# A change to a kernel

A Trainium2 kernel in Tile for eight cores. Each change is traced through the code before it is run; then its result is given, and at the end why.

## The inputs

From the reference program:

~~~python
kernel_name = 'mk_xattn_ffn_d1_seqx_r8_a8bc39'
~~~

The reference program's inputs, by name, type and shape, before any split over the cores:

~~~text
x: bfloat16 [8, 128, 256]
ctx_2048: bfloat16 [8, 128, 256]
L0_xattn_Wh: bfloat16 [2, 128, 128]
L0_xattn_wg_w: bfloat16 [256, 256]
L0_xattn_wo_w: bfloat16 [256, 256]
L0_xattn_gn_gamma: bfloat16 [256]
L0_xattn_gn_beta: bfloat16 [256]
L0_ffn_gate_w: bfloat16 [64, 256]
L0_ffn_w_gate_up: bfloat16 [64, 352, 256]
L0_ffn_w_down: bfloat16 [64, 256, 176]
L0_ffn_ws_gate_up: bfloat16 [704, 256]
L0_ffn_ws_down: bfloat16 [256, 352]
~~~

## The kernel

This version passes the check below.

~~~python
import numpy as np
import concourse.bass as bass
from concourse import mybir
BF = mybir.dt.bfloat16
F32 = mybir.dt.float32
ACTF = mybir.ActivationFunctionType
ALU = mybir.AluOpType
AX = mybir.AxisListType
CORES = ("core_a", "core_b", "hbm")
B, S, D, HD, H = 8, 128, 256, 128, 2
SL = 16
FF = 176
SLOTS = 32
def input_shard_spec():
    return {
        "x": (None, CORES, None),
        "L0_ffn_w_gate_up": (CORES, None, None),
        "L0_ffn_w_down": (CORES, None, None),
    }
def _mask_table():
    gam = 1.0 - 2.0 ** (-5.0 - np.arange(H, dtype=np.float64))
    idx = np.arange(S, dtype=np.float64)
    expo = idx[None, :] - idx[:, None]
    d = np.where(expo[None] <= 0, gam[:, None, None] ** expo[None], 0.0)
    dn = d / np.sqrt(d.sum(-1))[:, None, :] / np.sqrt(float(HD))
    m = dn.transpose(2, 0, 1)
    m = m.reshape(S, H, 8, SL).transpose(2, 0, 1, 3).reshape(8 * S, 1, H * SL)
    return np.concatenate([m, -m], axis=1).astype(np.float32)
ET = mybir.EngineType
def kernel(tc, ins, outs):
    nc = tc.nc
    with tc.sbuf_pool(name="sb", bufs=1) as sb, tc.psum_pool(name="ps", bufs=7) as ps, tc.psum_pool(name="psc", bufs=1) as psc:
        with tc.manual_schedule():
            _kernel(nc, tc, ins, outs, sb, ps, psc)
def _kernel(nc, tc, ins, outs, sb, ps, psc):
    out = outs[0]
    x_d, ctx_d = ins["x"], ins["ctx_2048"]
    wh_d, wg_d, wo_d = ins["L0_xattn_Wh"], ins["L0_xattn_wg_w"], ins["L0_xattn_wo_w"]
    gam_d, bet_d = ins["L0_xattn_gn_gamma"], ins["L0_xattn_gn_beta"]
    gate_d = ins["L0_ffn_gate_w"]
    wgu_d, wdn_d = ins["L0_ffn_w_gate_up"], ins["L0_ffn_w_down"]
    wsgu_d, wsdn_d = ins["L0_ffn_ws_gate_up"], ins["L0_ffn_ws_down"]
    mask_d = nc.inline_tensor(_mask_table(), name="decay_mask")
    V, A, P, SP = nc.vector, nc.scalar, nc.gpsimd, nc.sync
    mm = nc.tensor.matmul
    tp = nc.tensor.transpose
    def T(shape, dt, name):
        return sb.tile(shape, dt, name=name)
    def psf(name):
        return ps.tile([128, 512], F32, name=name, tag="bank")
    def psb(name):
        return ps.tile([128, 1024], BF, name=name, tag="bank")
    def cp(eng, dst, src):
        (A.copy if eng == "A" else V.tensor_copy)(dst, src)
    xall = T([128, 8, D], BF, "xall")
    rall = T([128, 8, 8], BF, "rall")
    z = T([128, 4, 2, 2, D], BF, "z")
    fin = T([128, B, D], BF, "fin")
    xs = T([128, D], BF, "xs")
    kn = T([128, B, D], BF, "kn")
    wh = T([128, H, HD], BF, "wh")
    wg = T([128, 2, D], BF, "wg")
    wo = T([128, 2, D], BF, "wo")
    gat2 = T([128, D], BF, "gat2")
    maskt = T([128, 2, H * SL], F32, "maskt")
    na = T([128, 8, D], BF, "na")
    nb = T([128, 8, D], BF, "nb")
    ncc = T([128, 8, D], BF, "ncc")
    dn = T([128, 8, 2, FF], BF, "dn")
    wsn = T([88, 8, D], BF, "wsn")
    wsd = T([128, 2, 352], BF, "wsd")
    gb = T([128, 2, 2], BF, "gb")
    ident = T([128, 128], BF, "ident")
    ones = T([128, 128], BF, "ones")
    A.dma_start(out=wh[:], in_=wh_d[:, :, :].rearrange("h d e -> d h e"))
    SP.dma_start(out=xs[:], in_=x_d[:, :, :].rearrange("b s d -> (b s) d"))
    A.dma_start(out=kn[:, 0:4], in_=ctx_d[0:4].rearrange("b t d -> t b d"))
    SP.dma_start(out=kn[:, 4:8], in_=ctx_d[4:8].rearrange("b t d -> t b d"))
    V.memset(ones[:], 1.0)
    P.affine_select(ident[:], ones[:], pattern=[[-1, 128]], compare_op=ALU.is_equal, fill=0.0, base=0, channel_multiplier=1)
    with nc.allow_non_contiguous_dma(reason="512 scalars"):
        P.dma_start(out=gb[:, 0], in_=gam_d[:].rearrange("(c p) -> p c", p=128))
        P.dma_start(out=gb[:, 1], in_=bet_d[:].rearrange("(c p) -> p c", p=128))
    V.memset(ncc[32:64], 0.0)
    pid = nc.sync.partition_id()
    SP.dma_start(out=wg[:], in_=wg_d[:, :].rearrange("(c p) n -> p c n", p=128))
    SP.dma_start(out=maskt[:], in_=mask_d[bass.ds(pid * 128, 128), :, :])
    SP.dma_start(out=wo[:], in_=wo_d[:, :].rearrange("(c p) n -> p c n", p=128))
    SP.dma_start(out=gat2[:], in_=gate_d[:, :].unsqueeze(0).to_broadcast([2, 64, D]))
    SP.dma_start(out=na[:], in_=wgu_d[:, 0:128, :].rearrange("e f h -> f e h"))
    SP.dma_start(out=nb[:], in_=wgu_d[:, FF:FF + 128, :].rearrange("e f h -> f e h"))
    SP.dma_start(out=wsn[:], in_=wsgu_d[:, :].rearrange("(c p) h -> p c h", p=88))
    SP.dma_start(out=ncc[0:48], in_=wgu_d[:, 128:FF, :].rearrange("e f h -> f e h"))
    SP.dma_start(out=ncc[64:112], in_=wgu_d[:, FF + 128:2 * FF, :].rearrange("e f h -> f e h"))
    SP.dma_start(out=dn[:], in_=wdn_d[:, :, :].rearrange("e (p t) f -> p e t f", t=2))
    SP.dma_start(out=wsd[:], in_=wsdn_d[:, :].rearrange("(p t) f -> p t f", t=2))
    lt = T([128, 128], BF, "lt")
    iot = T([128, SLOTS, 16], BF, "iot")
    zer = T([128, HD], BF, "zer")
    slot = T([128, 2], F32, "slot")
    sidx = T([128, 2], mybir.dt.int32, "sidx")
    vone = T([128, 1], BF, "vone")
    eps = T([128, 1], F32, "eps")
    dum = T([128, 1], F32, "dum")
    V.memset(vone[:], 1.0 / D)
    eps3 = T([128, 1], F32, "eps3")
    mhalf = T([128, 1], F32, "mhalf")
    ebase = T([128, 64], F32, "ebase")
    V.memset(eps[:], 1e-5)
    V.memset(eps3[:], 1e-3)
    V.memset(mhalf[:], -0.5)
    V.memset(ebase[:], float(np.e))
    V.memset(zer[:], 0.0)
    A.activation(dum[:], eps[:], ACTF.Silu)
    P.iota(sidx[:], pattern=[[0, 2]], base=0, channel_multiplier=1)
    a1s = [T([112, 512], BF, f"a1_{q}") for q in range(4)]
    gbf = T([128, 2], F32, "gbf")
    cctx = tc.collective(replica_groups=[list(range(8))], shared_outs=[xall[:], rall[:], z[:], fin[:]], sems=9)
    cc = cctx.__enter__()
    pc = psc.tile([128, 512], F32, name="p_c")
    def warm(n):
        for _ in range(n):
            mm(pc[:, 0:128], ones[:], ones[:], start=True, stop=True)
    wgt = T([128, 8, 2, 384], BF, "wgt")
    wd0 = T([128, 8, D], BF, "wd0")
    wd1 = T([112, 8, D], BF, "wd1")
    wst = T([128, 2, 8, 88], BF, "wst")
    wsdt = T([88, 4, D], BF, "wsdt")
    def p_gu(src, n, lo, c, g):
        def go(eng):
            pp = psb(f"p_gu{lo}_{c}{g}")
            for i in range(4):
                tp(pp[:, i * n:(i + 1) * n], src[0:n, 4 * g + i, c * 128:(c + 1) * 128], ident[0:n, 0:n])
            cp(eng, wgt[:, 4 * g:4 * g + 4, c, lo:lo + n], pp[:, 0:4 * n].rearrange("p (e f) -> p e f", e=4))
        return go
    def p_dn(q, k):
        def go(eng):
            pp = psb(f"p_dn{q}{k}")
            lo, n, dst = (0, 128, wd0) if k == 0 else (64, 112, wd1)
            for i in range(4):
                tp(pp[0:n, i * 128:(i + 1) * 128], dn[:, 2 * q + i // 2, i % 2, lo:lo + n], ident[:])
            cp(eng, dst[:, 2 * q:2 * q + 2], pp[0:n, 0:512].rearrange("p (e f) -> p e f", e=2))
        return go
    def p_ws(c, g):
        def go(eng):
            pp = psb(f"p_ws{c}{g}")
            for i in range(4):
                tp(pp[:, i * 88:(i + 1) * 88], wsn[:, 4 * g + i, c * 128:(c + 1) * 128], ident[0:88, 0:88])
            cp(eng, wst[:, c, 4 * g:4 * g + 4], pp[:, 0:352].rearrange("p (i f) -> p i f", i=4))
        return go
    def p_wsd(g):
        def go(eng):
            pp = psb(f"p_wsd{g}")
            for i in range(4):
                tp(pp[0:88, i * 128:(i + 1) * 128], wsd[:, i % 2, (2 * g + i // 2) * 88:(2 * g + i // 2 + 1) * 88], ident[:])
            cp(eng, wsdt[:, 2 * g:2 * g + 2], pp[0:88, 0:512].rearrange("p (i f) -> p i f", i=2))
        return go
    prep = [p_gu(na, 128, 0, c, 0) for c in range(2)]
    prep += [p_gu(nb, 128, 128, c, 0) for c in range(2)]
    prep += [p_gu(na, 128, 0, c, 1) for c in range(2)]
    prep += [p_gu(ncc, 112, 256, c, 0) for c in range(2)]
    prep += [p_ws(c, g) for g in range(2) for c in range(2)]
    prep += [p_dn(0, k) for k in range(2)]
    prep += [p_gu(nb, 128, 128, c, 1) for c in range(2)]
    prep += [p_gu(ncc, 112, 256, c, 1) for c in range(2)]
    prep += [p_wsd(g) for g in range(2)]
    prep += [p_dn(q, k) for q in range(1, 4) for k in range(2)]
    def fill(engs):
        for e in engs:
            if prep:
                prep.pop(0)(e)
    def rstd(name, src, e):
        t = T([128, 1], F32, name)
        P.tensor_tensor(t[:], src, e[:], op=ALU.add)
        P.tensor_tensor(t[:], t[:], mhalf[:], op=ALU.pow)
        return t
    def ksplit(q):
        pk = psb(f"p_kt{q}")
        for i in range(4):
            tp(pk[:, i * 128:(i + 1) * 128], kn[:, 2 * q + i // 2, (i % 2) * 128:(i % 2 + 1) * 128], ident[:])
        return pk
    kt = T([128, B, H, 128], BF, "kt")
    def kcopy(eng, q, pk):
        cp(eng, kt[:, 2 * q:2 * q + 2], pk[:, 0:512].rearrange("p (b h t) -> p b h t", b=2, h=2))
    warm(26)
    p0 = psb("p_wht")
    for h in range(H):
        tp(p0[:, h * 128:(h + 1) * 128], wh[:, h], ident[:])
    warm(4)
    wht = T([128, H, HD], BF, "wht")
    A.copy(wht[:], p0[:, 0:256].rearrange("p (h e) -> p h e", h=2))
    st = T([128, 6], F32, "ln1_st")
    V.bn_stats(st[:], xs[:])
    mv = T([128, 2], F32, "ln1_mv")
    V.bn_aggr(mv[:], st[:])
    r = rstd("ln1_r", mv[:, 1:2], eps)
    P.iota(iot[:], pattern=[[1, SLOTS], [0, 16]], base=1, channel_multiplier=0, allow_small_or_imprecise_dtypes=True)
    rs = T([128, H], F32, "rs")
    V.tensor_reduce(rs[:], wh[:], axis=AX.X, op=ALU.add)
    xn = T([128, D], BF, "xn")
    V.tensor_scalar(xn[:], xs[:], mv[:, 0:1], r[:], op0=ALU.subtract, op1=ALU.mult)
    nrs = T([128, H], F32, "nrs")
    V.tensor_single_scalar(nrs[:], rs[:], -1.0 / D, op=ALU.mult)
    p1 = psf("p_g")
    for h in range(H):
        mm(p1[:, h * 128:(h + 1) * 128], wht[:, h], wht[:, h], start=True, stop=True)
    p2 = psb("p_xt")
    for h in range(H):
        tp(p2[:, h * 128:(h + 1) * 128], xn[:, h * 128:(h + 1) * 128], ident[:])
    xt = T([128, H, 128], BF, "xt")
    V.tensor_copy(xt[:], p2[:, 0:256].rearrange("p (h e) -> p h e", h=2))
    wc = T([128, H, D], BF, "wc")
    def wcen(eng, h, g):
        eng.tensor_scalar(wc[:, h, g * HD:(g + 1) * HD], wh[:, h] if g == h else zer[:], nrs[:, h:h + 1], None, op0=ALU.add)
    wcen(P, 0, 0)
    wcen(P, 0, 1)
    P.tensor_copy(gbf[:], gb[:, 0])
    gm = T([128, H, HD], BF, "gm")
    A.copy(gm[:], p1[:, 0:256].rearrange("p (h e) -> p h e", h=2))
    pk0, pk1 = ksplit(0), ksplit(1)
    kcopy("A", 0, pk0)
    kcopy("V", 1, pk1)
    p3 = psf("p_u")
    for h in range(H):
        mm(p3[:, h * 128:(h + 1) * 128], gm[:, h], xt[:, h], start=True, stop=True)
    pk2 = ksplit(2)
    u = T([128, H, 128], BF, "u")
    V.tensor_copy(u[:], p3[:, 0:256].rearrange("p (h e) -> p h e", h=2))
    pk3 = ksplit(3)
    kcopy("A", 2, pk2)
    kcopy("V", 3, pk3)
    p7 = psf("p_w")
    for n in range(2):
        for c in range(2):
            mm(p7[:, n * 128:(n + 1) * 128], wg[:, c, n * 128:(n + 1) * 128], xt[:, c], start=(c == 0), stop=(c == 1))
    warm(3)
    p4 = psf("p_s")
    for h in range(H):
        for b in range(B):
            mm(p4[:, h * SL:(h + 1) * SL], kt[:, b, h], u[:, h, b * SL:(b + 1) * SL], start=(b == 0), stop=(b == B - 1))
    warm(5)
    wcen(V, 1, 0)
    am = T([128, 2, H * SL], F32, "am")
    V.tensor_tensor(am[:], p4[:, 0:H * SL].unsqueeze(1).to_broadcast([128, 2, H * SL]), maskt[:], op=ALU.mult)
    at = T([128, H * SL], BF, "at")
    V.scalar_tensor_tensor(at[:], am[:, 0], 1.0, am[:, 1], op0=ALU.max, op1=ALU.max)
    wr = T([128, 2, 128], BF, "wr")
    A.activation(wr[:], p7[:, 0:256].rearrange("p (n t) -> p n t", n=2), ACTF.Relu)
    wog = T([128, 2, D], BF, "wog")
    wob = T([128, 2, D], BF, "wob")
    for n in range(2):
        A.activation(wog[:, n], wo[:, n], ACTF.Copy, scale=gbf[:, n:n + 1])
    for n in range(2):
        P.tensor_scalar(wob[:, n], wo[:, n], gb[:, 1, n:n + 1], None, op0=ALU.mult)
    wcen(V, 1, 1)
    gsum = T([128, 1], F32, "gsum")
    V.tensor_reduce(gsum[:], gat2[:], axis=AX.X, op=ALU.add)
    p5 = psf("p_z")
    for h in range(H):
        for b in range(B):
            mm(p5[:, h * 128 + b * SL:h * 128 + (b + 1) * SL], kn[:, b, h * 128:(h + 1) * 128], at[:, h * SL:(h + 1) * SL], start=True, stop=True)
    zt = T([128, H, 128], BF, "zt")
    A.copy(zt[:, 1], p5[:, 128:256])
    V.tensor_copy(zt[:, 0], p5[:, 0:128])
    gmean = T([128, 1], F32, "gmean")
    V.tensor_single_scalar(gmean[:], gsum[:], 1.0 / D, op=ALU.mult)
    gcen = T([128, D], F32, "gcen")
    V.tensor_scalar(gcen[:], gat2[:], gmean[:], None, op0=ALU.subtract)
    ghl = T([128, D], BF, "ghl")
    P.tensor_copy(ghl[:], gcen[:])
    P.tensor_tensor(ghl[64:128], gcen[64:128], ghl[64:128], op=ALU.subtract)
    fill("A")
    p6 = psf("p_o")
    for n in range(2):
        for h in range(H):
            mm(p6[:, n * 128:(n + 1) * 128], wc[:, h, n * 128:(n + 1) * 128], zt[:, h], start=(h == 0), stop=(h == 1))
    p6v = p6[:, 0:256].rearrange("p (n t) -> p n t", n=2)
    yt = T([128, 2, 128], BF, "yt")
    V.tensor_tensor(yt[:], p6v, wr[:], op=ALU.mult)
    sq = T([128, 2, 128], BF, "sq")
    A.activation(sq[:], p6v, ACTF.Square)
    pr = psf("p_wb")
    for c in range(2):
        mm(pr[:, 0:D], wr[:, c], wob[:, c], start=(c == 0), stop=(c == 1))
    fill("A")
    xr = T([128, D], F32, "xr")
    V.tensor_tensor(xr[:], pr[:, 0:D], xs[:], op=ALU.add)
    p8 = psf("p_wo")
    for c in range(2):
        mm(p8[:, 0:D], yt[:, c], wog[:, c], start=(c == 0), stop=(c == 1))
    pv = psf("p_var")
    for c in range(2):
        mm(pv[:, 0:1], sq[:, c], vone[:], start=(c == 0), stop=(c == 1))
    vo = T([128, 1], F32, "gn_v")
    V.tensor_copy(vo[:], pv[:, 0:1])
    ro = rstd("gn_r", vo[:], eps3)
    pg = psb("p_gt")
    for c in range(2):
        tp(pg[:, c * 128:(c + 1) * 128], ghl[:, c * 128:(c + 1) * 128], ident[:])
    gt = T([128, 2, 2, 64], BF, "gt")
    A.copy(gt[:], pg[:, 0:256].rearrange("p (c k e) -> p c k e", c=2, k=2))
    fill("A")
    x1 = T([128, D], BF, "x1")
    V.scalar_tensor_tensor(x1[:], p8[:, 0:D], ro[:], xr[:], op0=ALU.mult, op1=ALU.add)
    px = psb("p_x1t")
    for c in range(2):
        tp(px[:, c * 128:(c + 1) * 128], x1[:, c * 128:(c + 1) * 128], ident[:])
    fill("A")
    x1t = T([128, 2, 128], BF, "x1t")
    V.tensor_copy(x1t[:], px[:, 0:256].rearrange("p (c t) -> p c t", c=2))
    st2 = T([128, 6], F32, "ln2_st")
    V.bn_stats(st2[:], x1[:])
    mv2 = T([128, 2], F32, "ln2_mv")
    V.bn_aggr(mv2[:], st2[:])
    r2 = rstd("ln2_r", mv2[:, 1:2], eps)
    P.affine_select(lt[:], ones[:], pattern=[[1, 128]], compare_op=ALU.is_gt, fill=0.0, base=0, channel_multiplier=-1)
    x2 = T([128, D], BF, "x2")
    V.tensor_scalar(x2[:], x1[:], mv2[:, 0:1], r2[:], op0=ALU.subtract, op1=ALU.mult)
    inc = cc.remote_dma_broadcast_einops(xall[:], x2[:], remote_sem=cc.sems[0], repeat="R p f -> S p R f")
    cc.wait_inc(cc.sems[0], inc, acquire=[xall[:]])
    pl = psf("p_lg")
    for c in range(2):
        for k in range(2):
            mm(pl[:, 0:64], x1t[:, c], gt[:, c, k], start=(c == 0 and k == 0), stop=(c == 1 and k == 1))
    fill("AA")
    lg = pl[:, 0:64]
    m8 = T([128, 8], F32, "m8")
    V.max(out=m8[:], in_=lg)
    msk = T([128, 64], BF, "msk")
    V.tensor_scalar(msk[:], lg, m8[:, 5:6], None, op0=ALU.is_ge)
    prk = psf("p_rk")
    mm(prk[:, 0:64], lt[:], msk[:], start=True, stop=True)
    eln = T([128, 64], F32, "eln")
    V.tensor_scalar(eln[:], lg, m8[:, 0:1], r2[:], op0=ALU.subtract, op1=ALU.mult)
    r1 = T([128, 64], BF, "r1")
    V.scalar_tensor_tensor(r1[:], prk[:, 0:64], 1.0, msk[:], op0=ALU.add, op1=ALU.mult)
    inc = cc.remote_dma_broadcast_einops(rall[:], r1[:], remote_sem=cc.sems[1], rearrange="R p (S e) -> S p R e")
    cc.wait_inc(cc.sems[1], inc, acquire=[rall[:]])
    ex = T([128, 64], F32, "ex")
    P.tensor_tensor(ex[:], ebase[:], eln[:], op=ALU.pow)
    pz = psb("p_x2t")
    for c in range(2):
        tp(pz[:, c * 128:(c + 1) * 128], x2[:, c * 128:(c + 1) * 128], ident[:])
    r1e = T([128, 8, 8, 16], BF, "r1e")
    wre = T([128, 8, 8, 16], BF, "wre")
    P.tensor_copy(r1e[:], r1[:].rearrange("p (r e) -> p e r", r=8).unsqueeze(3).to_broadcast([128, 8, 8, 16]))
    x2t = T([128, 2, 128], BF, "x2t")
    V.tensor_copy(x2t[:], pz[:, 0:256].rearrange("p (c t) -> p c t", c=2))
    fill("VAV")
    esum = T([128, 1], F32, "esum")
    V.tensor_reduce(esum[:], ex[:], axis=AX.X, op=ALU.add)
    exm = T([128, 64], F32, "exm")
    s6 = T([128, 1], F32, "s6")
    V.scalar_tensor_tensor(exm[:], ex[:], 1.0, msk[:], op0=ALU.mult, op1=ALU.mult, accum_out=s6[:])
    den = T([128, 1], F32, "den")
    V.scalar_tensor_tensor(den[:], esum[:], 1e-20, s6[:], op0=ALU.mult, op1=ALU.add)
    rden = T([128, 1], F32, "rden")
    V.reciprocal(rden[:], den[:])
    wts = T([128, 8, 8], BF, "wts")
    V.tensor_scalar(wts[:].rearrange("p e r -> p r e"), exm[:].rearrange("p (r e) -> p r e", r=8), rden[:], None, op0=ALU.mult)
    P.tensor_copy(wre[:], wts[:].unsqueeze(3).to_broadcast([128, 8, 8, 16]))
    for q in range(4):
        P.memset(a1s[q][:], 0.0)
    V.tensor_single_scalar(sidx[:], sidx[:], 15, op=ALU.bitwise_and)
    V.tensor_single_scalar(slot[:, 0:1], sidx[:, 0:1], 1.0, op=ALU.add)
    V.tensor_single_scalar(slot[:, 1:2], sidx[:, 1:2], 17.0, op=ALU.add)
    fill("AVAVA")
    pd = T([128, 4, SLOTS, 8, 2], BF, "pd")
    xd = T([128, 2, 4, 8, 2, 2, 16], BF, "xd")
    y = T([128, 4, 2, 2, D], BF, "y")
    acts = {}
    def onehot(q):
        V.tensor_tensor(pd[:, q], rall[:, :, 2 * q:2 * q + 2].unsqueeze(1).to_broadcast([128, SLOTS, 8, 2]),
                        iot[:].rearrange("p j (s e) -> p j s e", e=2), op=ALU.is_equal)
    def dispatch(q, engs):
        for c in range(2):
            pq = psf(f"p_xd{q}{c}")
            for s in range(8):
                mm(pq[:, s * 64:(s + 1) * 64], xall[:, s, c * 128:(c + 1) * 128], pd[:, q, :, s].rearrange("p j e -> p e j"), start=True, stop=True)
            cp(engs[c], xd[:, c, q].rearrange("p s e h j -> p (s e h j)"), pq[:])
    def gateup(q):
        g0, tl, u0 = psf(f"p_g0{q}"), psf(f"p_tl{q}"), psf(f"p_u0{q}")
        for dst, lo, n in ((g0, 0, 128), (tl, 256, 112), (u0, 128, 128)):
            for k in range(2):
                for c in range(2):
                    mm(dst[0:n, k * 256:(k + 1) * 256], wgt[:, 2 * q + k, c, lo:lo + n],
                       xd[:, c, q, :, k].rearrange("p s h j -> p h s j"), start=(c == 0), stop=(c == 1))
        s0 = T([128, 512], BF, f"s0_{q}")
        s1 = T([48, 512], BF, f"s1_{q}")
        a0 = T([128, 512], BF, f"a0_{q}")
        a1 = a1s[q]
        A.activation(s0[:], g0[:], ACTF.Silu)
        A.activation(s1[:], tl[0:48, :], ACTF.Silu)
        V.tensor_tensor(a1[64:112, :], tl[64:112, :], s1[:], op=ALU.mult)
        V.tensor_tensor(a0[:], u0[:], s0[:], op=ALU.mult)
        acts[q] = (a0, a1)
    def send(q, k0, k1, sem):
        inc = cc.remote_dma_broadcast_einops(z[:, q, k0:k1].rearrange("p k h d -> p (k h d)"), y[:, q, k0:k1].rearrange("p k h d -> p (k h d)"),
                                             remote_sem=sem, rearrange="R (S p) f -> S (R p) f")
        cc.wait_inc(sem, inc, acquire=[z[:, q, k0:k1]])
    def down(q, last=False):
        a0, a1 = acts[q]
        for k in range(2):
            e = 2 * q + k
            py = psf(f"p_y{e}")
            for hf in range(2):
                cols = slice(k * 256 + hf * 128, k * 256 + (hf + 1) * 128)
                mm(py[:, hf * 256:(hf + 1) * 256], a0[:, cols], wd0[:, e], start=True, stop=False)
                mm(py[:, hf * 256:(hf + 1) * 256], a1[:, cols], wd1[:, e], start=False, stop=True)
            if last:
                A.copy(y[:, q, k, 0], py[:, 0:256])
                V.tensor_copy(y[:, q, k, 1], py[:, 256:512])
                send(q, k, k + 1, cc.sems[2 + q + k])
            else:
                cp("V" if k == 0 else "A", y[:, q, k], py[:].rearrange("p (h d) -> p h d", h=2))
        if not last:
            send(q, 0, 2, cc.sems[2 + q])
    pwt = T([128, 8, 2, 128], BF, "pwt")
    def combine(q, last):
        for k in range(2):
            for hf in range(2):
                mm(pc[:, 0:D], pwt[:, 2 * q + k, hf], z[:, q, k, hf], start=False, stop=(last and k == 1 and hf == 1))
    sg, su = psf("p_sg"), psf("p_su")
    for dst, o in ((sg, 0), (su, 4)):
        for i in range(4):
            for c in range(2):
                mm(dst[0:88, i * 128:(i + 1) * 128], wst[:, c, o + i], x2t[:, c], start=(c == 0), stop=(c == 1))
    ssil = T([88, 4, 128], BF, "ssil")
    A.activation(ssil[:], sg[0:88, :].rearrange("p (i t) -> p i t", i=4), ACTF.Silu)
    sact = T([88, 4, 128], BF, "sact")
    V.tensor_tensor(sact[:], su[0:88, :].rearrange("p (i t) -> p i t", i=4), ssil[:], op=ALU.mult)
    pr1, pwv = psb("p_r1t"), psb("p_wtt")
    for e in range(8):
        tp(pr1[:, e * 128:(e + 1) * 128], r1e[:, e].rearrange("p r j -> p (r j)"), ident[:])
    r1t = T([128, 8, 128], BF, "r1t")
    wtt = T([128, 8, 128], BF, "wtt")
    po = T([128, 2, 8, 128], BF, "po")
    onehot(0)
    dispatch(0, "AV")
    for q in range(1, 4):
        onehot(q)
    dispatch(1, "AV")
    V.tensor_copy(r1t[:], pr1[:].rearrange("p (e t) -> p e t", e=8))
    gateup(0)
    for e in range(8):
        tp(pwv[:, e * 128:(e + 1) * 128], wre[:, e].rearrange("p r j -> p (r j)"), ident[:])
    A.copy(wtt[:], pwv[:].rearrange("p (e t) -> p e t", e=8))
    for hf in range(2):
        V.tensor_scalar(po[:, hf], r1t[:], slot[:, hf:hf + 1], None, op0=ALU.is_equal)
        P.tensor_tensor(pwt[:, :, hf], po[:, hf], wtt[:], op=ALU.mult)
    fill("AVAVAV")
    gateup(1)
    dispatch(2, "AA")
    fill("AV")
    for i in range(4):
        mm(pc[:, 0:D], sact[:, i], wsdt[:, i], start=(i == 0), stop=False)
    down(0)
    gateup(2)
    dispatch(3, "AA")
    fill("AVAV")
    down(1)
    gateup(3)
    down(2)
    down(3, True)
    for q in range(4):
        combine(q, q == 3)
    fo = T([128, D], BF, "fo")
    V.tensor_tensor(fo[:].rearrange("p (k t) -> p t k", t=2), pc[:, 0:D].rearrange("p (t k) -> p t k", t=2),
                    x1[:].rearrange("p (k t) -> p t k", t=2), op=ALU.add)
    for h in range(2):
        inc = cc.remote_dma_broadcast_einops(fin[:, 4 * h:4 * h + 4], fo[64 * h:64 * h + 64], remote_sem=cc.sems[7 + h],
                                             repeat="R (b s) f -> S (R s) b f", sizes={"s": SL})
        cc.wait_inc(cc.sems[7 + h], inc, acquire=[fin[:, 4 * h:4 * h + 4]])
    cctx.__exit__(None, None, None)
    for h in range(2):
        (SP, A)[h].dma_start(out=out[4 * h:4 * h + 4].rearrange("b p d -> p b d"), in_=fin[:, 4 * h:4 * h + 4])
~~~

## The check

Each version is built for the chip and then run in the instruction-level simulator with its race detector on. The run must end, and the outputs must be finite and agree with the reference within bounds. A version can fail by a data race, a semaphore race, a deadlock, NaN or inf, wrong values, a read of memory that it has not written, or a refusal by the build. The simulator fills memory that was never written with NaN and refuses most reads of bytes that still belong to an earlier tile. Tile gives a tile its slot at its first write; tiles of one tag take their slots in the order in which the code first writes them, while other ready work may be reordered; a deadlock over slots is found when the kernel is built.

## Change 1, to the kernel above

~~~diff
--- before.py
+++ after.py
@@ -104,14 +104,10 @@
     dum = T([128, 1], F32, "dum")
     V.memset(vone[:], 1.0 / D)
     eps3 = T([128, 1], F32, "eps3")
-    mhalf = T([128, 1], F32, "mhalf")
-    ebase = T([128, 64], F32, "ebase")
     V.memset(eps[:], 1e-5)
     V.memset(eps3[:], 1e-3)
-    V.memset(mhalf[:], -0.5)
-    V.memset(ebase[:], float(np.e))
     V.memset(zer[:], 0.0)
-    A.activation(dum[:], eps[:], ACTF.Silu)
+    A.activation(dum[:], eps[:], ACTF.Abs_reciprocal_sqrt)
     P.iota(sidx[:], pattern=[[0, 2]], base=0, channel_multiplier=1)
     a1s = [T([112, 512], BF, f"a1_{q}") for q in range(4)]
     gbf = T([128, 2], F32, "gbf")
@@ -171,8 +167,7 @@
                 prep.pop(0)(e)
     def rstd(name, src, e):
         t = T([128, 1], F32, name)
-        P.tensor_tensor(t[:], src, e[:], op=ALU.add)
-        P.tensor_tensor(t[:], t[:], mhalf[:], op=ALU.pow)
+        A.activation(t[:], src, ACTF.Abs_reciprocal_sqrt, bias=e[:], scale=1.0)
         return t
     def ksplit(q):
         pk = psb(f"p_kt{q}")
@@ -188,12 +183,12 @@
         tp(p0[:, h * 128:(h + 1) * 128], wh[:, h], ident[:])
     warm(4)
     wht = T([128, H, HD], BF, "wht")
-    A.copy(wht[:], p0[:, 0:256].rearrange("p (h e) -> p h e", h=2))
     st = T([128, 6], F32, "ln1_st")
     V.bn_stats(st[:], xs[:])
     mv = T([128, 2], F32, "ln1_mv")
     V.bn_aggr(mv[:], st[:])
     r = rstd("ln1_r", mv[:, 1:2], eps)
+    A.copy(wht[:], p0[:, 0:256].rearrange("p (h e) -> p h e", h=2))
     P.iota(iot[:], pattern=[[1, SLOTS], [0, 16]], base=1, channel_multiplier=0, allow_small_or_imprecise_dtypes=True)
     rs = T([128, H], F32, "rs")
     V.tensor_reduce(rs[:], wh[:], axis=AX.X, op=ALU.add)
@@ -255,13 +250,13 @@
     wcen(V, 1, 1)
     gsum = T([128, 1], F32, "gsum")
     V.tensor_reduce(gsum[:], gat2[:], axis=AX.X, op=ALU.add)
-    p5 = psf("p_z")
+    p5 = [psf(f"p_z{h}") for h in range(H)]
     for h in range(H):
         for b in range(B):
-            mm(p5[:, h * 128 + b * SL:h * 128 + (b + 1) * SL], kn[:, b, h * 128:(h + 1) * 128], at[:, h * SL:(h + 1) * SL], start=True, stop=True)
+            mm(p5[h][:, b * SL:(b + 1) * SL], kn[:, b, h * 128:(h + 1) * 128], at[:, h * SL:(h + 1) * SL], start=True, stop=True)
     zt = T([128, H, 128], BF, "zt")
-    A.copy(zt[:, 1], p5[:, 128:256])
-    V.tensor_copy(zt[:, 0], p5[:, 0:128])
+    A.copy(zt[:, 1], p5[1][:, 0:128])
+    V.tensor_copy(zt[:, 0], p5[0][:, 0:128])
     gmean = T([128, 1], F32, "gmean")
     V.tensor_single_scalar(gmean[:], gsum[:], 1.0 / D, op=ALU.mult)
     gcen = T([128, D], F32, "gcen")
@@ -270,44 +265,44 @@
     P.tensor_copy(ghl[:], gcen[:])
     P.tensor_tensor(ghl[64:128], gcen[64:128], ghl[64:128], op=ALU.subtract)
     fill("A")
-    p6 = psf("p_o")
-    for n in range(2):
-        for h in range(H):
-            mm(p6[:, n * 128:(n + 1) * 128], wc[:, h, n * 128:(n + 1) * 128], zt[:, h], start=(h == 0), stop=(h == 1))
-    p6v = p6[:, 0:256].rearrange("p (n t) -> p n t", n=2)
+    p6 = [psf(f"p_o{i}") for i in range(2)]
+    for i in range(2):
+        for n in range(2):
+            for h in range(H):
+                mm(p6[i][:, n * 128:(n + 1) * 128], wc[:, h, n * 128:(n + 1) * 128], zt[:, h], start=(h == 0), stop=(h == 1))
+    p6v = [p[:, 0:256].rearrange("p (n t) -> p n t", n=2) for p in p6]
     yt = T([128, 2, 128], BF, "yt")
-    V.tensor_tensor(yt[:], p6v, wr[:], op=ALU.mult)
+    V.tensor_tensor(yt[:], p6v[0], wr[:], op=ALU.mult)
     sq = T([128, 2, 128], BF, "sq")
-    A.activation(sq[:], p6v, ACTF.Square)
+    A.activation(sq[:], p6v[1], ACTF.Square)
     pr = psf("p_wb")
     for c in range(2):
         mm(pr[:, 0:D], wr[:, c], wob[:, c], start=(c == 0), stop=(c == 1))
-    fill("A")
     xr = T([128, D], F32, "xr")
     V.tensor_tensor(xr[:], pr[:, 0:D], xs[:], op=ALU.add)
+    warm(2)
+    pv = psf("p_var")
+    for c in range(2):
+        mm(pv[:, 0:1], sq[:, c], vone[:], start=(c == 0), stop=(c == 1))
     p8 = psf("p_wo")
     for c in range(2):
         mm(p8[:, 0:D], yt[:, c], wog[:, c], start=(c == 0), stop=(c == 1))
-    pv = psf("p_var")
-    for c in range(2):
-        mm(pv[:, 0:1], sq[:, c], vone[:], start=(c == 0), stop=(c == 1))
-    vo = T([128, 1], F32, "gn_v")
-    V.tensor_copy(vo[:], pv[:, 0:1])
-    ro = rstd("gn_r", vo[:], eps3)
+    ro = rstd("gn_r", pv[:, 0:1], eps3)
     pg = psb("p_gt")
     for c in range(2):
         tp(pg[:, c * 128:(c + 1) * 128], ghl[:, c * 128:(c + 1) * 128], ident[:])
     gt = T([128, 2, 2, 64], BF, "gt")
-    A.copy(gt[:], pg[:, 0:256].rearrange("p (c k e) -> p c k e", c=2, k=2))
     fill("A")
+    warm(4)
     x1 = T([128, D], BF, "x1")
     V.scalar_tensor_tensor(x1[:], p8[:, 0:D], ro[:], xr[:], op0=ALU.mult, op1=ALU.add)
     px = psb("p_x1t")
     for c in range(2):
         tp(px[:, c * 128:(c + 1) * 128], x1[:, c * 128:(c + 1) * 128], ident[:])
-    fill("A")
+    A.copy(gt[:], pg[:, 0:256].rearrange("p (c k e) -> p c k e", c=2, k=2))
     x1t = T([128, 2, 128], BF, "x1t")
-    V.tensor_copy(x1t[:], px[:, 0:256].rearrange("p (c t) -> p c t", c=2))
+    A.copy(x1t[:], px[:, 0:256].rearrange("p (c t) -> p c t", c=2))
+    warm(4)
     st2 = T([128, 6], F32, "ln2_st")
     V.bn_stats(st2[:], x1[:])
     mv2 = T([128, 2], F32, "ln2_mv")
@@ -322,7 +317,7 @@
     for c in range(2):
         for k in range(2):
             mm(pl[:, 0:64], x1t[:, c], gt[:, c, k], start=(c == 0 and k == 0), stop=(c == 1 and k == 1))
-    fill("AA")
+    fill("AV")
     lg = pl[:, 0:64]
     m8 = T([128, 8], F32, "m8")
     V.max(out=m8[:], in_=lg)
@@ -337,7 +332,9 @@
     inc = cc.remote_dma_broadcast_einops(rall[:], r1[:], remote_sem=cc.sems[1], rearrange="R p (S e) -> S p R e")
     cc.wait_inc(cc.sems[1], inc, acquire=[rall[:]])
     ex = T([128, 64], F32, "ex")
-    P.tensor_tensor(ex[:], ebase[:], eln[:], op=ALU.pow)
+    esum = T([128, 1], F32, "esum")
+    A.activation(ex[:], eln[:], ACTF.Exp, accum_out=esum[:])
+    A.activation(dum[:], esum[:], ACTF.Silu)
     pz = psb("p_x2t")
     for c in range(2):
         tp(pz[:, c * 128:(c + 1) * 128], x2[:, c * 128:(c + 1) * 128], ident[:])
@@ -346,9 +343,7 @@
     P.tensor_copy(r1e[:], r1[:].rearrange("p (r e) -> p e r", r=8).unsqueeze(3).to_broadcast([128, 8, 8, 16]))
     x2t = T([128, 2, 128], BF, "x2t")
     V.tensor_copy(x2t[:], pz[:, 0:256].rearrange("p (c t) -> p c t", c=2))
-    fill("VAV")
-    esum = T([128, 1], F32, "esum")
-    V.tensor_reduce(esum[:], ex[:], axis=AX.X, op=ALU.add)
+    fill("VVV")
     exm = T([128, 64], F32, "exm")
     s6 = T([128, 1], F32, "s6")
     V.scalar_tensor_tensor(exm[:], ex[:], 1.0, msk[:], op0=ALU.mult, op1=ALU.mult, accum_out=s6[:])
@@ -364,7 +359,7 @@
     V.tensor_single_scalar(sidx[:], sidx[:], 15, op=ALU.bitwise_and)
     V.tensor_single_scalar(slot[:, 0:1], sidx[:, 0:1], 1.0, op=ALU.add)
     V.tensor_single_scalar(slot[:, 1:2], sidx[:, 1:2], 17.0, op=ALU.add)
-    fill("AVAVA")
+    fill("VAVAVAV")
     pd = T([128, 4, SLOTS, 8, 2], BF, "pd")
     xd = T([128, 2, 4, 8, 2, 2, 16], BF, "xd")
     y = T([128, 4, 2, 2, D], BF, "y")
@@ -402,17 +397,18 @@
         a0, a1 = acts[q]
         for k in range(2):
             e = 2 * q + k
-            py = psf(f"p_y{e}")
+            py = [psf(f"p_y{e}{i}") for i in range(2 if last else 1)]
             for hf in range(2):
                 cols = slice(k * 256 + hf * 128, k * 256 + (hf + 1) * 128)
-                mm(py[:, hf * 256:(hf + 1) * 256], a0[:, cols], wd0[:, e], start=True, stop=False)
-                mm(py[:, hf * 256:(hf + 1) * 256], a1[:, cols], wd1[:, e], start=False, stop=True)
+                o = py[1][:, 0:256] if last and hf else py[0][:, hf * 256:(hf + 1) * 256]
+                mm(o, a0[:, cols], wd0[:, e], start=True, stop=False)
+                mm(o, a1[:, cols], wd1[:, e], start=False, stop=True)
             if last:
-                A.copy(y[:, q, k, 0], py[:, 0:256])
-                V.tensor_copy(y[:, q, k, 1], py[:, 256:512])
+                A.copy(y[:, q, k, 0], py[0][:, 0:256])
+                V.tensor_copy(y[:, q, k, 1], py[1][:, 0:256])
                 send(q, k, k + 1, cc.sems[2 + q + k])
             else:
-                cp("V" if k == 0 else "A", y[:, q, k], py[:].rearrange("p (h d) -> p h d", h=2))
+                cp("V" if k == 0 else "A", y[:, q, k], py[0][:].rearrange("p (h d) -> p h d", h=2))
         if not last:
             send(q, 0, 2, cc.sems[2 + q])
     pwt = T([128, 8, 2, 128], BF, "pwt")
@@ -462,6 +458,7 @@
     gateup(3)
     down(2)
     down(3, True)
+    assert not prep
     for q in range(4):
         combine(q, q == 3)
     fo = T([128, D], BF, "fo")
~~~

### Trace

1. Hunks in order.
 - Constants: `mhalf` and `ebase` go; the warm-up activation becomes `Abs_reciprocal_sqrt`.
 - `rstd`: two Pool ops become one ACT activation with `bias=e[:]`.
 - `A.copy(wht...)` moves below the first `rstd`.
 - `p5` becomes two tiles of tag `bank`; `p6` becomes two tiles with the same product in each.
 - One fill after `p_wb` goes, `warm(2)` enters, `pv` precedes `p8`, `vo` goes and ACT reads `pv`.
 - The `gt` copy moves below `px`, `x1t` moves to ACT, `warm(4)` enters twice, a second fill goes.
 - Fill strings become "AV", "VVV" and "VAVAVAV".
 - `ex` and `esum` come from one ACT Exp with `accum_out`; a Silu of `esum` into `dum` follows.
 - `down`: the last trip uses two tiles per expert. An assert on `prep` is added.

2. Removed names. `mhalf` was read only in `rstd`, `ebase` only in the old `ex` line, and `vo` only in the old `ro` line. All three readers are rewritten. `esum` is now created before `A.activation(ex[:], ...)`, and its later declaration and reduce are both deleted. No name is left dangling.

3. `rstd` operands. First call: `src` is `mv[:, 1:2]`, F32 in SBUF, written by `V.bn_aggr`; `eps` is filled by `V.memset(eps[:], 1e-5)`. The third call has the same shapes. The second passes `pv[:, 0:1]`, a PSUM column, to ACT with `eps3` as bias; the Trainium skill's PSUM page lets ScalarE read PSUM. The value is 1/sqrt(|var + eps|), and var + eps is positive, so it equals the old power of -0.5 up to table error. The ScalarE page warns about `Rsqrt` and `Reciprocal` accuracy, not about this function, whose budget it does not give. A gross error would spoil the result, but a few ulp vanish in the bf16 outputs. This stays a small residual risk.

4. Does moving `A.copy(wht)` make a cycle? ACT now waits on `mv`, which needs only `xs`, loaded by SP, and two V ops. PE then waits on `wht` for `p_g`. V's ops before `mv` need nothing from PE. The chain runs one way.

5. Split `p5`. For h=0, b=0..7 the matmuls write columns 0..127 of `p_z0`; for h=1 the same columns of `p_z1`. Readers: `p5[1][:, 0:128]` goes to `zt[:, 1]`, `p5[0][:, 0:128]` to `zt[:, 0]`. Head indices agree and all 128 columns are written. Each matmul has `start=True, stop=True`, so cleared bits do no harm.

6. Split `p6`. For each i, n=0 takes h=0 (start) and h=1 (stop), then n=1 does. The groups within a bank run one after the other, so the second start clears no open group. V reads `p6v[0]` and ACT reads `p6v[1]`: two banks, both holding the full product. `yt` takes one PSUM input, within the VectorE limit.

7. `warm` writes `pc[:, 0:128]` with start and stop. Could the new calls break the accumulation in `pc`? The final group begins at `mm(pc[:, 0:D], sact[:, 0], ..., start=(i == 0))`, much later on PE, and the added calls all precede it. Nothing reads `pc` until `fo`. The operand `ones` was written near the top.

8. Slots: seven for tag `bank`. By first write the tiles run: 1 p_wht, 2 p_g, 3 p_xt, 4 p_kt0, 5 p_kt1, 6 p_u, 7 p_kt2, 8 p_kt3, 9 p_w, 10 p_s, 11 p_z0, 12 p_z1, 13 fill, 14 p_o0, 15 p_o1, 16 p_wb, 17 p_var, 18 p_wo, 19 p_gt, 20 fill, 21 p_x1t, 22 p_lg, 23–24 fills, 25 p_rk, 26 p_x2t, 27–36 fills, 37 p_sg, 38 p_su, 39 p_r1t. Tile n can take the slot of n-7 if that tile's last reader stands earlier.
 - 16 after 9: `wr` is earlier. 17 after 10: `am` is earlier. 18 and 19 after 11 and 12: the `zt` copies.
 - 21 after 14: `yt`. 22 after 15: `sq`. 23 after 16: `xr`. 24 after 17: `ro`. 25 after 18: `x1`.
 - 26 after 19: the moved `gt` copy still precedes `pl`, so it precedes `p_x2t`. 28 after 21: `x1t`.
 - 29 after 22: `lg` is last read by `eln`, earlier. 32 after 25: `r1`, earlier.
 Every reader comes before the write that needs its slot, so no cycle arises here.

9. Later slots. `p_r1t` is 39, the four dispatch tiles 40–43, and `gateup(0)` takes 44–46; `p_u00` (46) can take the slot of 39, which `V.tensor_copy(r1t...)` reads just before `gateup(0)`. Then `p_wtt` is 47. At the tail: gateup(3) has three tiles, then p_y4, p_y5, p_y60, p_y61, p_y70, p_y71. p_y70 follows `p_g03` by seven, already read by Silu; p_y71 follows `p_tl3`, read by the multiply. No wait points forward.

10. `down` indexing. For q=3, k=0, hf=0: `o` is `py[0][:, 0:256]`; hf=1: `py[1][:, 0:256]`. ACT copies the first into `y[:, 3, 0, 0]`, V the second into `y[:, 3, 0, 1]`. For q=0, hf=1: `last` is False, so `o` is `py[0][:, 256:512]` and `py[0][:]` is read whole. Semaphores are untouched: 2+3+0=5 and 6. The names p_y60 to p_y71 clash with none.

11. Does `prep` empty, and in time? The list holds 2+2+2+2+4+2+2+2+2+6 = 26 items. Fills: 1, 1, 2, 3, 7 make 14; then 6, 2, 4 make 26. The assert holds. By 14 the items are p_gu group 0 of na, nb and ncc, na group 1, all four p_ws and p_dn(0), which `p_sg`, gateup(0), gateup(1) and down(0) need. By 20 come nb and ncc group 1 and both p_wsd, before the `wsdt` matmuls and gateup(2). By 26 come the other p_dn items, before `down(1)`. No weight is read unwritten.

12. `ex` and `esum`. `eln` is F32 SBUF written by V; ACT writes `ex` and the row sum, which replaces the old V reduce over the same 64 values. `eln` is at most about zero, so Exp stays finite. The Silu writes only `dum`, which nobody reads, with a finite input. V's `exm` and `den` read these afterwards, with Tile's waits.

13. `x1t` and `gt` on ACT: PE's `pl` needs both, while ACT needs only `pg` and `px`, written earlier on PE. Table switches between Abs_reciprocal_sqrt, Exp and Silu need a load each; the ScalarE page says the back end places them.

14. Weighing: slots, indices, fill counts and bank ownership all close. The riskiest new access is ACT reading `pv[:, 0:1]`, closed by the ordered pair of `pv` matmuls in a bank of their own. What remains is the accuracy or acceptance of `Abs_reciprocal_sqrt`. The forecast is a pass.

Verdict before the run: it passes the check (chance of passing: 85 in 100).

### Result

The version passed the check.

## Why change 1 passed

A near version read memory that it had not written, or went out of bounds:

~~~text
concourse.bass_interp.WorkerFailure: Worker process crashed during simulation: 1 (exit code 1), 2 (exit code 1), 3 (exit code 1), 4 (exit code 1), 5 (exit code 1), 6 (exit code 1), 7 (exit code 1), 8 (exit code 1)
Worker 1 raised RuntimeError: Attempt to read data for sbuf tensor wd0_172 (id: 41) accessed memory that's uninitialized
(The other workers' errors are in this exception's `raised`, and on stderr.)
~~~

From that version to this one:

~~~diff
--- before.py
+++ after.py
@@ -360,5 +360,5 @@
     V.tensor_single_scalar(slot[:, 0:1], sidx[:, 0:1], 1.0, op=ALU.add)
     V.tensor_single_scalar(slot[:, 1:2], sidx[:, 1:2], 17.0, op=ALU.add)
-    fill("AVAVA")
+    fill("VAVAVAV")
     pd = T([128, 4, SLOTS, 8, 2], BF, "pd")
     xd = T([128, 2, 4, 8, 2, 2, 16], BF, "xd")
@@ -459,4 +459,5 @@
     down(2)
     down(3, True)
+    assert not prep
     for q in range(4):
         combine(q, q == 3)
~~~

The change was most likely to break in the `fill` counts. `prep` holds 2+2+2+2+4+2+2+2+2+6 = 26 items, and `fill` pops one per letter. The old strings came to 1+1+1+1+2+3+5+6+2+4 = 26. Change 1 drops two `fill("A")` calls, so the remaining calls with "AVAVA" come to 1+1+2+3+5+6+2+4 = 24.

`fill("VAVAVAV")` restores two letters and makes 26. Items leave from the front by `prep.pop(0)(e)`, so with 24 the two left over are the last, `p_dn(3, 0)` and `p_dn(3, 1)`. These alone write `wd0[:, 6:8]` and `wd1[:, 6:8]`.

The near version has exactly that shortage, and the message reports an uninitialized read of `wd0_172`. The reading instruction is not named; likely it is `mm(o, a0[:, cols], wd0[:, e], start=True, stop=False)` in `down(3, True)` with `e` = 6. `assert not prep` writes nothing, but stops the Python trace if an item remains.

Order holds too. 14 items run before `gateup(0)`, 20 before `gateup(1)`, 22 before the `wsdt` matmuls and 26 before `down(1)`. The deciding rule, that every slice a matmul reads must be written before it is read, comes from the check and the message; the counts come from the code. The simulator pass does not settle the accuracy of `Abs_reciprocal_sqrt` on the chip (not run there).

The trace in hindsight. The forecast was right. Step 11 decided it: 26 items, 14 after "VAVAVAV", then 6, 2 and 4.

Two false details, neither affecting the outcome. Step 9 says "then p_y4, p_y5"; `psf(f"p_y{e}{i}")` gives `p_y40` and `p_y50`, and the slot distance of seven is unaffected. Step 11 lists "na group 1" among the items that "`p_sg`, gateup(0), gateup(1) and down(0) need"; that group holds experts 4 to 7, first read in `gateup(2)`.

The result settles, for the build and the simulator, the doubt left in step 14: `Abs_reciprocal_sqrt` was accepted and accurate enough for the check. That the back end places the table loads of step 13 rests on the ScalarE page; that the three functions "need a load each" is in neither that page, which does not name the sets of `Abs_reciprocal_sqrt` and `Silu`, nor a printed line.

To carry over. When calls that drain a list of deferred producers are removed or resized, recount the list against the remaining calls and check that each producer runs before its first reader; the last items are the ones lost.
